# A change to a kernel

A Trainium2 kernel in raw Bass for eight cores. Each change is traced through the code before it is run; then its result is given, and at the end why.

## The inputs

From the reference program:

~~~python
kernel_name = 'mk_xattn_seq_d4_seqx_r4_e0c585'
~~~

The reference program's inputs, by name, type and shape, before any split over the cores:

~~~text
x: float32 [8, 256, 256]
ctx_1024: float32 [8, 256, 256]
mask_Bx1x1xS2_if1: int32 [8, 1, 1, 256]
mask_Bx1xSxS2_if1: int32 [8, 1, 256, 256]
L0_xattn_sa_wq: float32 [256, 256]
L0_xattn_sa_bq: float32 [256]
L0_xattn_sa_wk: float32 [256, 256]
L0_xattn_sa_bk: float32 [256]
L0_xattn_sa_wv: float32 [256, 256]
L0_xattn_sa_bv: float32 [256]
L0_xattn_sa_wo: float32 [256, 256]
L0_xattn_sa_bo: float32 [256]
L0_xattn_ca_wq: float32 [256, 256]
L0_xattn_ca_bq: float32 [256]
L0_xattn_ca_wk: float32 [256, 256]
L0_xattn_ca_bk: float32 [256]
L0_xattn_ca_wv: float32 [256, 256]
L0_xattn_ca_bv: float32 [256]
L0_xattn_ca_wo: float32 [256, 256]
L0_xattn_ca_bo: float32 [256]
L0_xattn_ffn_w1: float32 [1024, 256]
L0_xattn_ffn_b1: float32 [1024]
L0_xattn_ffn_w2: float32 [256, 1024]
L0_xattn_ffn_b2: float32 [256]
L0_xattn_ln1_g: float32 [256]
L0_xattn_ln1_b: float32 [256]
L0_xattn_ln2_g: float32 [256]
L0_xattn_ln2_b: float32 [256]
L0_xattn_ln3_g: float32 [256]
L0_xattn_ln3_b: float32 [256]
L1_xattn_e_wq: float32 [256, 256]
L1_xattn_e_wk: float32 [256, 256]
L1_xattn_e_wv: float32 [256, 256]
L1_xattn_e_wm: float32 [256, 256]
L1_xattn_e_w1: float32 [256, 512]
L1_xattn_e_w2: float32 [512, 256]
L1_xattn_e_g1: float32 [256]
L1_xattn_e_b1: float32 [256]
L1_xattn_e_g2: float32 [256]
L1_xattn_e_b2: float32 [256]
L1_xattn_d_wq0: float32 [256, 256]
L1_xattn_d_wk0: float32 [256, 256]
L1_xattn_d_wv0: float32 [256, 256]
L1_xattn_d_wm0: float32 [256, 256]
L1_xattn_d_wq1: float32 [256, 256]
L1_xattn_d_wk1: float32 [256, 256]
L1_xattn_d_wv1: float32 [256, 256]
L1_xattn_d_wm1: float32 [256, 256]
L1_xattn_d_w1: float32 [256, 512]
L1_xattn_d_w2: float32 [512, 256]
L1_xattn_d_g0: float32 [256]
L1_xattn_d_b0: float32 [256]
L1_xattn_d_g1: float32 [256]
L1_xattn_d_b1: float32 [256]
L1_xattn_d_g2: float32 [256]
L1_xattn_d_b2: float32 [256]
L2_xattn_sa_ln_g: float32 [256]
L2_xattn_sa_ln_b: float32 [256]
L2_xattn_sa_in_w: float32 [768, 256]
L2_xattn_sa_in_b: float32 [768]
L2_xattn_sa_out_w: float32 [256, 256]
L2_xattn_sa_out_b: float32 [256]
L2_xattn_ca_q_ln_g: float32 [256]
L2_xattn_ca_q_ln_b: float32 [256]
L2_xattn_ca_kv_ln_g: float32 [256]
L2_xattn_ca_kv_ln_b: float32 [256]
L2_xattn_ca_in_w: float32 [768, 256]
L2_xattn_ca_in_b: float32 [768]
L2_xattn_ca_out_w: float32 [256, 256]
L2_xattn_ca_out_b: float32 [256]
L2_xattn_moe_ln_g: float32 [256]
L2_xattn_moe_ln_b: float32 [256]
L2_xattn_router_w: float32 [8, 256]
L2_xattn_router_b: float32 [8]
L2_xattn_e_fc1_w: float32 [8, 1024, 256]
L2_xattn_e_fc1_b: float32 [8, 1024]
L2_xattn_e_fc2_w: float32 [8, 256, 1024]
L2_xattn_e_fc2_b: float32 [8, 256]
L3_xattn_mmha_wq: float32 [256, 256]
L3_xattn_mmha_wq_b: float32 [256]
L3_xattn_mmha_wk: float32 [256, 256]
L3_xattn_mmha_wk_b: float32 [256]
L3_xattn_mmha_wv: float32 [256, 256]
L3_xattn_mmha_wv_b: float32 [256]
L3_xattn_mmha_wo: float32 [256, 256]
L3_xattn_mmha_wo_b: float32 [256]
L3_xattn_mha_wq: float32 [256, 256]
L3_xattn_mha_wq_b: float32 [256]
L3_xattn_mha_wk: float32 [256, 256]
L3_xattn_mha_wk_b: float32 [256]
L3_xattn_mha_wv: float32 [256, 256]
L3_xattn_mha_wv_b: float32 [256]
L3_xattn_mha_wo: float32 [256, 256]
L3_xattn_mha_wo_b: float32 [256]
L3_xattn_ln1_g: float32 [256]
L3_xattn_ln1_b: float32 [256]
L3_xattn_ln2_g: float32 [256]
L3_xattn_ln2_b: float32 [256]
L3_xattn_ln3_g: float32 [256]
L3_xattn_ln3_b: float32 [256]
L3_xattn_ffn_w1: float32 [256, 1024]
L3_xattn_ffn_b1: float32 [1024]
L3_xattn_ffn_w2: float32 [1024, 256]
L3_xattn_ffn_b2: float32 [256]
~~~

## The kernel

This version passes the check below. Parts that the changes do not touch are left out, as marked.

~~~python
from contextlib import ExitStack
import numpy as np
import concourse.bass as bass
from concourse import mybir
F32 = mybir.dt.float32
F32R = mybir.dt.float32r
BF16 = mybir.dt.bfloat16
I32 = mybir.dt.int32
U32 = mybir.dt.uint32
ALU = mybir.AluOpType
ACT = mybir.ActivationFunctionType
AX = mybir.AxisListType
P = 128
B = 8
S = 256
# ... lines 16 to 36 left out
UNITS = ["L0s", "L0c", "L0f1", "L0f2", "L1e", "L1ef", "L1s", "L1c", "L1df", "L2s", "L2c"] + \
# ... lines 38 to 43 left out
ROWS = {"L0s": ["L0_xattn_sa_bv", "L0_xattn_sa_bo", "L0_xattn_ln1_g", "L0_xattn_ln1_b"],
# ... lines 45 to 47 left out
        "L1s": ["L1_xattn_d_g0", "L1_xattn_d_b0"], "L1c": ["L1_xattn_d_g1", "L1_xattn_d_b1"],
# ... lines 49 to 59 left out
        "@L2_xattn_sa_in_b:0", "@L2_xattn_sa_in_b:1", "@L2_xattn_ca_in_b:0", "@L2_xattn_ca_in_b:1",
        "L3_xattn_mmha_wq_b", "L3_xattn_mmha_wk_b", "L3_xattn_mha_wq_b", "L3_xattn_mha_wk_b",
        "L2_xattn_sa_ln_g", "L2_xattn_sa_ln_b", "L2_xattn_ca_q_ln_g", "L2_xattn_ca_q_ln_b",
        "L2_xattn_ca_kv_ln_g", "L2_xattn_ca_kv_ln_b", "L2_xattn_moe_ln_g", "L2_xattn_moe_ln_b",
        "L3_xattn_ln1_g", "L3_xattn_ln1_b", "L3_xattn_ln2_g", "L3_xattn_ln2_b",
        "L3_xattn_ln3_g", "L3_xattn_ln3_b"]
COFF = {}
_o = 0
for _n, _k in [(n, NF) for n in COLS] + [("L0_xattn_ffn_b1", 8), ("L3_xattn_ffn_b1", 8),
                                         ("experts", NE * FE // P), ("router_w", NF * NE), ("router_b", NE),
                                         ("iota", NE), ("key_ones", 1), ("query_ones", 1), ("even", 1), ("odd", 1), ("heads", 2 * 2 * G), ("ident", P),
                                         ("blocks", LB)]:
    COFF[_n] = _o
    _o += _k
NCOLS = _o
WARM = {
    "L0s": dict(front=0, turned=6, rows=0, columns=0, weighted=0, spread=0),
    "L0c": dict(front=4, turned=0, rows=0, columns=0, weighted=0, spread=0),
    "L2s": dict(front=20, turned=0, rows=0, columns=0, weighted=0, spread=0),
    "L2c": dict(front=0, turned=0, rows=0, columns=0, weighted=0, spread=0),
# ... lines 80 to 87 stand in the diff
    "Experts": dict(front=18, turned=4, logits=6),
}
def piece(x):
    return slice(x * PIECE, (x + 1) * PIECE)
class Mark:
    def __init__(self, sem, base):
        self.sem, self.base = sem, base
    def at(self, k):
        return self.sem, self.base + k
class Core:
    def __init__(self, nc, ctx, d):
        self.nc, self.ctx, self.d = nc, ctx, d
        sb = lambda n, s, t=F32: ctx.enter_context(nc.sbuf_tensor(n, s, t))
        def two_kinds(n, s):
            with nc.sbuf_tensor(n, s, F32) as plain:
                pass
            return plain, sb(n + "_r", s, F32R)
        self.sems, self.counts = {}, {}
        self.X = sb("X", [P, NT, D])
        self.C = sb("C", [P, NT, D])
        self.xn = sb("xn", [P, NT, D])
        self.ctx_in = sb("ctx_in", [P, NT, D])
# ... lines 110 to 163 left out
        self.psum = ctx.enter_context(nc.psum_tensor("psum", [P, 8, 512], F32))
# ... lines 165 to 173 left out
    def keep_warm(self, pe, n, bank):
        for _ in range(n):
            pe.matmul(self.psum[:, bank, :], self.ident_bf[:, :], self.still,
                      start=True, stop=True)
# ... lines 178 to 182 left out
    def bank(self, i, a=2):
# ... lines 184 to 191 left out
    def unit_ready(self, name):
        i = UINDEX[name]
        return self.unit_in[i % RING].sem, 16 * (i // RING + 1)
# ... lines 195 to 199 left out
class Turn:
    BANKS = 0, 2
    def __init__(self, c, src, ready, out, ln=None, by_tile=True, takes=1):
        self.c, self.src, self.ready, self.out, self.ln = c, src, ready, out, ln
        self.behind = [NT - 1 - t if by_tile else 0 for t in range(NT)]
        self.turned = c.mark("turned", NF)
        self.taken_a = c.mark("turn_taken_act", takes)
        self.taken_v = c.mark("turn_taken_dve", takes)
    def tensor(self, pe):
        c = self.c
        ready, last = self.ready
        pe.wait_ge(*self.taken_a.at(0))
        pe.wait_ge(*self.taken_v.at(0))
        for t in range(NT):
            pe.wait_ge(ready, last - self.behind[t])
            for f in range(NF):
                m = pe.transpose(c.psum[:, self.BANKS[f], t * P:(t + 1) * P], self.src[:, t, f * P:(f + 1) * P], c.ident)
                if t == NT - 1:
                    m.then_inc(self.turned.sem, 1)
    def scalar(self, a):
        c = self.c
        a.wait_ge(*self.turned.at(1))
# ... lines 222 to 226 left out
    def vector(self, v):
        c = self.c
        v.wait_ge(*self.turned.at(2))
# ... lines 230 to 237 left out
class SplitTurn(Turn):
    def __init__(self, c, src, ready, ln=None):
        super().__init__(c, src, ready, c.xT, ln, takes=1 if ln else 0)
        self.hi_a, self.hi_v = c.mark("turn_hi_act", 1 if ln else NF), c.mark("turn_hi_dve", 1 if ln else 0)
        self.lo = c.mark("turn_lo", NF)
    def scalar(self, a):
        c = self.c
        if self.ln:
            a.wait_ge(*self.turned.at(1))
            gain = dict(bias=c.col(self.ln[1], 0), scale=c.col(self.ln[0], 0))
# ... lines 248 to 250 left out
        for f in range(NF):
            a.wait_ge(*self.turned.at(f + 1))
            a.activation(c.xh[:, f, :], c.half(self.BANKS[f]), ACT.Copy).then_inc(self.hi_a.sem, 1)
    def vector(self, v):
        c = self.c
        if self.ln:
            v.wait_ge(*self.turned.at(NF))
# ... lines 258 to 291 left out
class Norm:
    def __init__(self, c, src, ready):
        self.c, self.src, self.from_ = c, src, ready
        self.r = Rstd(c)
        self.normed = c.mark("normed", NT)
        self.ready = self.normed.at(NT)
# ... lines 298 to 304 left out
    def apply(self, v):
        c = self.c
        v.wait_ge(*self.r.rstd.at(1))
        for t in range(NT):
            v.tensor_scalar(c.xn[:, t, :], self.src[:, t, :], c.mv[:, t, 0:1], c.rstd[:, t:t + 1],
# ... lines 310 to 313 left out
class Finish:
    def __init__(self, c, kind, layer, state, state_ready, bias, g):
# ... lines 316 to 319 left out
        self.ready = self.x_done.at(NT)
# ... lines 321 to 324 left out
    def gpsimd(self, pool):
        c = self.c
        row = self.bias if self.kind != "inner" else self.g + 1
        pool.wait_ge(*c.rows_ready(self.layer))
        pool.wait_ge(*self.from_)
        pool.wait_ge(*self.x_done.at(0))
        pool.tensor_tensor(c.xb[:, :, :], self.state[:, :, :],
                           c.row(self.layer, row).unsqueeze(1).broadcast_to([P, NT, D]), ALU.add
                           ).then_inc(self.xb.sem, 1)
# ... lines 334 to 376 left out
class Attention:
# ... lines 378 to 383 left out
    def __init__(self, c, name, state_ready, bq, bk, kind, g, mask=None, ln=None, kvT=None, kv_ready=None, by_tile=True):
        self.c, self.name, self.bq, self.bk, self.mask = c, name, bq, bk, mask
        self.cross = kvT is not None
# ... lines 387 to 389 left out
        self.norm = Norm(c, c.X, state_ready) if ln else None
        self.turn = Turn(c, c.xn if ln else c.X, self.norm.ready if ln else state_ready, c.xT, ln, by_tile)
# ... lines 392 to 412 left out
        self.fin = Finish(c, kind, name, c.X, state_ready, 1, g)
        self.ready = self.fin.ready
        c.unit_done[name] = self.fin.out_psum.at(NT)
        self.fill = None
        self.start = None
        self.next = None
# ... lines 419 to 423 left out
    def step(self, engine):
        if self.fill:
            next(self.fill[engine])
    def k_proj(self, pe, f):
        project_features(self.c, pe, self.c.half(self.K_BANK[f]), self.c.unit(self.name), NF * D, D, f, self.kvT
                         ).then_inc(self.k_psum.sem, 1)
# ... lines 430 to 432 left out
    def v_proj(self, pe, t):
        c = self.c
        w, out = c.unit(self.name), c.bank(self.V_BANK)
        for k in range(NF):
            a = 2 * NF * D + k * D
            m = pe.matmul(out[:, t, :], self.kvT[:, k, t * P:(t + 1) * P], w[:, a:a + D], start=k == 0, stop=k == NF - 1)
        if t == NT - 1:
            m.then_inc(self.v_psum.sem, 1)
    def own_values(self, pe, t):
        self.keys_there(pe, 1, 1)
        pe.wait_ge(*self.c.unit_ready(self.name))
        if self.fill:
            pe.wait_ge(*self.values_bank)
        self.v_proj(pe, t)
# ... lines 447 to 573 left out
    def values(self, pe, b, k):
# ... lines 575 to 582 left out
        if self.fill and b == self.BLOCKS // 2 and k == 0:
# ... lines 584 to 615 left out
    def product(self, pe, f):
# ... lines 617 to 619 left out
        for t in range(NT):
# ... lines 621 to 623 left out
            if f == NF - 1:
                m.then_inc(self.fin.out_psum.sem, 1)
# ... lines 626 to 634 left out
    def context_keys(self, pe, f):
        pe.wait_ge(*self.c.unit_ready(self.name))
        pe.wait_ge(*self.kv_ready)
        self.k_proj(pe, f)
    def front(self, pe):
        c = self.c
        warm = WARM[self.name]
        if self.cross:
            self.context_keys(pe, 1)
            for t in range(NT):
                self.v_proj(pe, t)
            self.stack_k(pe, 0)
        c.keep_warm(pe, warm["front"], self.GUARD_BANK)
# ... lines 648 to 652 left out
        c.keep_warm(pe, warm["turned"], self.GUARD_BANK)
        if self.start:
# ... lines 655 to 659 left out
            for f in range(NF):
                self.k_proj(pe, f)
# ... lines 662 to 665 left out
            self.start.turn_context(pe)
        else:
            pe.wait_ge(*c.unit_ready(self.name))
            self.turn.done(pe)
            for f in range(NF):
                self.q_proj(pe, f)
                if not self.cross:
                    self.k_proj(pe, f)
# ... lines 674 to 677 left out
        if self.start:
            for mark in self.start.ready:
# ... lines 680 to 687 left out
        c.keep_warm(pe, warm["rows"], self.GUARD_BANK)
        self.score_rows(pe, 4)
        self.score_rows(pe, 5)
    def middle_self(self, pe):
# ... lines 692 to 694 left out
        if self.fill:
# ... lines 696 to 704 left out
        if self.fill:
# ... lines 706 to 712 left out
        if self.fill:
# ... lines 714 to 738 left out
    def middle_cross(self, pe):
# ... lines 740 to 743 left out
        if self.fill:
# ... lines 745 to 747 left out
        else:
            self.c.keep_warm(pe, WARM[self.name]["columns"], 5)
# ... lines 750 to 783 left out
    def tensor(self, pe):
        c = self.c
        warm = WARM[self.name]
        self.front(pe)
# ... lines 788 to 802 left out
        c.keep_warm(pe, warm["weighted"], 5)
        self.sums(pe, 1, 1)
        self.product(pe, 0)
        self.spread_reciprocals(pe, 1)
        if self.next:
            self.next.context_keys(pe, 0)
        else:
            c.keep_warm(pe, warm["spread"], 5)
        self.product(pe, 1)
# ... lines 812 to 847 left out
    def scalar(self, a):
# ... lines 849 to 851 left out
        if self.norm:
            self.norm.scalar(a)
# ... lines 854 to 860 left out
        if self.start:
# ... lines 862 to 865 left out
            self.start.take_context(a)
# ... lines 867 to 883 left out
        for b in range(self.BLOCKS):
            if b >= 2:
                a.wait_ge(*self.pv.at(b - 1))
            for n in range(self.UNITS):
# ... lines 888 to 890 left out
                bias = dict(bias=c.key_bias[:, k:k + 1]) if self.mask == "keys" else {}
# ... lines 892 to 900 left out
        if self.next:
            self.next.k_split(a, 0)
        self.fin.scalar(a)
# ... lines 904 to 994 left out
    def vector(self, v):
        c = self.c
        if self.norm:
            self.norm.find(v)
            if self.cross:
                self.k_rest(v, 0)
            self.norm.apply(v)
# ... lines 1002 to 1047 left out
        if self.next and not self.next.norm:
            self.next.k_rest(v, 0)
        self.fin.vector(v)
    def gpsimd(self, pool):
        c = self.c
        if self.start:
            self.start.double_context(pool)
        pool.wait_ge(*self.maxed.at(1))
        self.fin.gpsimd(pool)
        self.step("gpsimd")
        if self.start:
            self.start.set_keys(pool)
        for layer, *which in self.ahead:
            layer.split_ahead(pool, *which)
    def sync(self, sp):
        pass
def three_pass(pe, out, lh, ll, rh, rl, first, last):
    pe.matmul(out, lh, rh, start=first, stop=False)
    pe.matmul(out, lh, rl, start=False, stop=False)
    return pe.matmul(out, ll, rh, start=False, stop=last)
class FeedForward:
    BANKS = (1, 3, 4, 5, 6, 7)
    def __init__(self, c, name, units, hi_slots, hidden, state, state_ready, b1, kind, bias, g, ln=None, full=None):
        self.full = c.hid if full is None else full
        self.hid_hi, self.hid_lo = c.tile(0), c.tile(3)
        self.banks = len(self.BANKS)
# ... lines 1074 to 1080 stand in the diff
        self.n = hidden // P
        self.w_hi, self.w_lo = c.mark("ffn_weights_hi", PIECES * len(units)), c.mark("ffn_weights_lo", PIECES * len(units))
        self.hid_psum = c.mark("hidden_psum", self.n)
        self.hi, self.lo = c.mark("hidden_hi", self.n), c.mark("hidden_lo", self.n)
        self.full_a, self.full_v = c.mark("hidden_act", self.n // 2), c.mark("hidden_dve", self.n // 2)
        self.fin = Finish(c, kind, name, state, state_ready, bias, g)
        self.ready = self.fin.ready
        c.unit_done[units[0]] = self.hid_psum.at(self.n)
        c.unit_done[units[-1]] = self.fin.out_psum.at(NT)
    def weights(self, m):
        i = UINDEX[self.units[m]] % RING
        return self.c.hi[self.hi_slots[m]], self.c.ring_lo[i]
    def split_ahead(self, pool, m):
        c = self.c
        w = c.unit(self.units[m])
        hi, lo = self.weights(m)
        pool.wait_ge(*c.unit_ready(self.units[m]))
        if self.place_left:
            pool.wait_ge(*self.place_left[m])
        for x in range(PIECES):
# ... lines 1101 to 1106 left out
    def taken(self, j):
        return (self.full_a, self.full_v)[j % 2].at(j // 2 + 1)
    def tensor(self, pe):
        c, n = self.c, self.n
        if self.fill:
            next(self.fill["tensor"])
        c.keep_warm(pe, WARM[self.name]["front"], self.BANKS[0])
        self.turn.tensor(pe)
        if self.beside:
            self.beside.turn(pe)
        c.keep_warm(pe, WARM[self.name]["turned"], self.BANKS[0])
        pe.wait_ge(*self.w_lo.at(PIECES))
        self.turn.hi_done(pe)
        wh, wl = self.weights(0)
        for j in range(n):
            if j >= self.banks:
                pe.wait_ge(*self.taken(j - self.banks))
            out = c.half(self.BANKS[j % self.banks])
            columns = [slice(k * self.hidden + j * P, k * self.hidden + (j + 1) * P) for k in range(NF)]
            for k in range(NF):
                pe.matmul(out, wh[:, columns[k]], c.xh[:, k, :], start=k == 0, stop=False)
                pe.matmul(out, wl[:, columns[k]], c.xh[:, k, :], start=False, stop=False)
            if j == 0:
                self.turn.done(pe)
# ... lines 1131 to 1145 stand in the diff
                q = slice(t * P, (t + 1) * P)
                m = three_pass(pe, c.half(2 * t), self.hid_hi[:, j, q], self.hid_lo[:, j, q], wh[:, a:a + D], wl[:, a:a + D],
                               j == 0, j == n - 1)
                if j == n - 1:
                    m.then_inc(self.fin.out_psum.sem, 1)
    def scalar(self, a):
        c = self.c
        if self.norm:
            self.norm.scalar(a)
        if self.fill:
            next(self.fill["scalar"])
        self.turn.scalar(a)
        if self.beside:
            self.beside.take(a)
        for j in range(self.n):
            a.wait_ge(*self.hid_psum.at(j + 1))
            bias = dict(bias=c.col(self.b1, j)) if self.b1 else {}
            src = c.half(self.BANKS[j % self.banks])
# ... lines 1164 to 1173 stand in the diff
        if self.norm:
            self.norm.vector(v)
        self.turn.vector(v)
        for j in range(self.n):
            if j % 2:
                v.wait_ge(*self.hi.at(j + 1))
                src = c.half(self.BANKS[j % self.banks])
                if self.b1:
                    i = v.tensor_scalar(self.full[:, j, :], src, c.col(self.b1, j), 0.0, ALU.add, ALU.max)
                else:
                    i = v.tensor_scalar(self.full[:, j, :], src, 0.0, None, ALU.max)
                i.then_inc(self.full_v.sem, 1)
# ... lines 1186 to 1193 stand in the diff
        if self.fill:
            next(self.fill["gpsimd"])
    def sync(self, sp):
        pass
class LinearAttention:
    Q, K, V, KV, MSG = (1, 2), 3, 4, 5, 6
    TURNED = 1, 3
# ... lines 1201 to 1212 stand in the diff
        self.k_psum, self.k_ex, self.k_rl, self.ke = mk(kv + "k_psum", 1), mk(kv + "k_exp", 1), mk(kv + "k_relu", 1), mk(kv + "k", 1)
        self.v_psum, self.vo, self.kv_psum, self.bd = mk(kv + "v_psum", 1), mk(kv + "v", 1), mk(kv + "kv_psum", 1), mk(kv + "blocks", 1)
        self.msg_psum, self.den, self.rcp, self.ms = mk("lin_msg_psum", 1), mk("lin_den", 1), mk("lin_rcp", 1), mk("lin_msg", NT)
        self.msg_turned, self.mt_a, self.mt_v = mk("lin_turned", NF), mk("lin_turned_act", 1), mk("lin_turned_dve", 1)
        self.fin = Finish(c, "inner", name, state, state_ready, None, g)
        self.ready = self.fin.ready
        c.unit_done[name] = self.fin.out_psum.at(NT)
        part = lambda i: c.hid[:, 2 * i:2 * i + 2, :]
        self.t_ex, self.t_rl, self.t_kex, self.t_krl = part(0), part(1), part(2), part(3)
        self.qT, self.kt, self.mT, self.vo_sb, self.bd_sb, self.kvT = c.rcp, c.on, c.y, c.vo, c.bd, c.xT
        if self.cross:
            self.t_kex, self.t_krl = c.pv_sb[:, 0, :, :], c.pv_sb[:, 1, :, :]
            self.kt, self.vo_sb, self.kvT = c.picked, c.vo_ctx, c.cT
            self.bd_sb = c.pv_sb[:, 0, :, :].rearrange("p i s -> p (i s)")[:, 0:NF * LB].rearrange("p (f n) -> p f n", f=NF)
        self.KVP = c.psum[:, self.KV, 0:NF * LB].rearrange("p (f n) -> p f n", f=NF)
        self.MSP = c.psum[:, self.MSG:self.MSG + NT, 0:NF * LB].rearrange("p t (f n) -> p t f n", f=NF)
    def k_proj(self, pe):
        project_tokens(self.c, pe, self.c.bank(self.K), self.c.unit(self.name), NF * D, self.kvT).then_inc(self.k_psum.sem, 1)
    def v_proj(self, pe):
        project_tokens(self.c, pe, self.c.bank(self.V), self.c.unit(self.name), 2 * NF * D, self.kvT).then_inc(self.v_psum.sem, 1)
    def kv(self, pe):
        pe.wait_ge(*self.ke.at(1))
        pe.wait_ge(*self.vo.at(1))
        for f in range(NF):
            for t in range(NT):
                m = pe.matmul(self.KVP[:, f, :], self.kt[:, t, f * P:(f + 1) * P], self.vo_sb[:, t, f, :], start=t == 0, stop=t == NT - 1)
        m.then_inc(self.kv_psum.sem, 1)
    def turn_context(self, pe):
        c = self.c
        pe.wait_ge(*self.context_ready)
        for f in range(NF):
            for t in range(NT):
                m = pe.transpose(c.bank(self.C_TURN)[:, f, t * P:(t + 1) * P], self.context[:, t, f * P:(f + 1) * P], c.ident)
        m.then_inc(self.c_turned.sem, 1)
    def take_context(self, a):
        a.wait_ge(*self.c_turned.at(1))
        a.activation(self.kvT[:, :, :], self.c.bank(self.C_TURN), ACT.Copy).then_inc(self.c_taken.sem, 1)
# ... lines 1250 to 1260 stand in the diff
        pe.wait_ge(*c.unit_ready(self.name))
        self.turn.done(pe)
        if not self.cross:
            self.k_proj(pe)
            self.v_proj(pe)
        for f in range(NF):
            project_features(c, pe, c.half(self.Q[f]), w, 0, D, f, c.xT).then_inc(self.q_psum.sem, 1)
# ... lines 1268 to 1281 stand in the diff
            for t in range(NT):
                m = pe.transpose(c.psum[:, self.TURNED[f], t * P:(t + 1) * P], c.z[:, t, f * P:(f + 1) * P], c.ident)
            m.then_inc(self.msg_turned.sem, 1)
        c.keep_warm(pe, WARM[self.name]["product"], self.MSG)
        for f in range(NF):
            pe.wait_ge(*(self.mt_a, self.mt_v)[f].at(1))
            for t in range(NT):
                a = 3 * NF * D + f * D
                m = pe.matmul(c.half(2 * t), self.mT[:, f, t * P:(t + 1) * P], w[:, a:a + D], start=f == 0, stop=f == NF - 1,
                              skip_group_check=True)
                if f == NF - 1:
                    m.then_inc(self.fin.out_psum.sem, 1)
    def k_parts(self, a):
        k = self.c.bank(self.K)
        a.wait_ge(*self.k_psum.at(1))
        a.activation(self.t_kex, k, ACT.Exp).then_inc(self.k_ex.sem, 1)
        a.activation(self.t_krl, k, ACT.Relu).then_inc(self.k_rl.sem, 1)
    def take_values(self, a):
        a.wait_ge(*self.v_psum.at(1))
# ... lines 1301 to 1311 stand in the diff
        for f in range(NF):
# ... lines 1313 to 1324 stand in the diff
            v.scalar_tensor_tensor(self.kt[:, :, :], self.t_kex, 1.0, self.t_krl, ALU.min, ALU.add).then_inc(self.ke.sem, 1)
        for f in range(NF):
            v.wait_ge(*self.q_ex.at(f + 1))
            v.wait_ge(*self.q_rl.at(f + 1))
# ... lines 1329 to 1336 stand in the diff
        v.reciprocal(c.lrcp[:, :, :, :], c.lden[:, :, :, :]).then_inc(self.rcp.sem, 1)
        v.wait_ge(*self.rcp.at(1))
        for t in range(NT):
            v.tensor_tensor(c.z[:, t, :].rearrange("p (f j d) -> p f j d", f=NF, d=LD),
                            self.MSP[:, t, :, 0:P].rearrange("p f (j d) -> p f j d", d=LD),
                            c.lrcp[:, t, :, :].unsqueeze(3).broadcast_to([P, NF, P // LD, LD]), ALU.mult
                            ).then_inc(self.ms.sem, 1)
        v.wait_ge(*self.msg_turned.at(2))
        v.tensor_copy(self.mT[:, 1, :], c.half(self.TURNED[1])).then_inc(self.mt_v.sem, 1)
        self.fin.vector(v)
    def heads_apart(self, v):
        c = self.c
        v.wait_ge(*self.kv_psum.at(1))
        blocks = c.cols[:, COFF["blocks"]:COFF["blocks"] + LB]
        v.tensor_tensor(self.bd_sb[:, :, :], self.KVP, blocks.unsqueeze(1).broadcast_to([P, NF, LB]), ALU.mult).then_inc(self.bd.sem, 1)
    def put_keys_together(self, pool):
        pool.wait_ge(*self.k_ex.at(1))
        pool.tensor_scalar(self.kt[:, :, :], self.t_kex, 1.0, None, ALU.min).then_inc(self.k_min.sem, 1)
        pool.wait_ge(*self.k_min.at(1))
# ... lines 1356 to 1364 stand in the diff
    BANK = 7
    def __init__(self, c, context_ready):
        self.c = c
        self.place_left = None
        self.bank_left = None
        self.norm = Norm(c, c.ctx_in, context_ready)
        self.turned, self.taken = c.mark("normed_context_turned", 1), c.mark("normed_context_taken", NF)
        self.ready = self.taken.at(NF)
    def turn(self, pe):
        c = self.c
        pe.wait_ge(*self.norm.ready)
        pe.wait_ge(*self.bank_left)
        for f in range(NF):
            for t in range(NT):
                m = pe.transpose(c.bank(self.BANK)[:, f, t * P:(t + 1) * P], c.xn[:, t, f * P:(f + 1) * P], c.ident)
        m.then_inc(self.turned.sem, 1)
    def take(self, a):
        c = self.c
        a.wait_ge(*self.turned.at(1))
        for f in range(NF):
            a.activation(c.ctxnT[:, f, :], c.bank(self.BANK)[:, f, :], ACT.Identity, bias=c.col("L2_xattn_ca_kv_ln_b", f),
                         scale=c.col("L2_xattn_ca_kv_ln_g", f)).then_inc(self.taken.sem, 1)
    def apply(self, v):
        v.wait_ge(*self.place_left)
        self.norm.apply(v)
class ContextLayers:
    BANK = 7
    HIDDEN = 7, 6
    STEPS = 13
    def __init__(self, c, state_ready):
        self.c, self.from_ = c, state_ready
        mk = lambda name, k: c.mark("context_" + name, k)
        self.psum, self.taken = mk("psum", self.STEPS), mk("taken", self.STEPS)
        self.exp, self.keys, self.queries = mk("exp", 2), mk("keys", 2), mk("queries", 2)
        self.den, self.rcp, self.message = mk("den", NT), mk("reciprocal", NT), mk("message", NT)
        self.stats, self.mv = mk("ln_stats", 2 * NT), mk("ln_mv", 2 * NT)
        self.log, self.rstd = mk("ln_log", 2), mk("ln_rstd", 2)
        self.xb, self.scaled, self.done = mk("plus_bias", 2), mk("scaled", 2 * NT), mk("done", 2 * NT)
        self.ready = self.done.at(2 * NT)
        self.bank = c.bank(self.BANK)
        self.norm = None
# ... lines 1406 to 1412 stand in the diff
            for t in range(NT):
                m = pe.transpose(self.bank[:, f, t * P:(t + 1) * P], src[:, t, f * P:(f + 1) * P], self.c.ident)
        m.then_inc(self.psum.sem, 1)
    def tensor(self, pe):
        c = self.c
        w, w1 = c.unit("L1e"), c.unit("L1ef")
        blocks = self.bank.rearrange("p a n -> p (a n)")[:, 0:NF * LB].rearrange("p (f n) -> p f n", f=NF)
        pe.wait_ge(*self.from_)
        self.turn(pe, c.C, 1)
        yield
        pe.wait_ge(*c.unit_ready("L1e"))
        pe.wait_ge(*self.taken.at(1))
        project_tokens(c, pe, self.bank, w, NF * D, c.cT).then_inc(self.psum.sem, 1)
        yield
        pe.wait_ge(*self.taken.at(2))
        project_tokens(c, pe, self.bank, w, 2 * NF * D, c.cT).then_inc(self.psum.sem, 1)
        yield
        pe.wait_ge(*self.taken.at(3))
        for f in range(NF):
# ... lines 1432 to 1434 left out
        pe.wait_ge(*self.taken.at(4))
# ... lines 1436 to 1441 left out
        pe.wait_ge(*self.queries.at(2))
        for t in range(NT):
            pe.wait_ge(*self.taken.at(5 + t))
# ... lines 1445 to 1448 left out
        pe.wait_ge(*self.taken.at(7))
        self.turn(pe, c.xn, 8)
        yield
        pe.wait_ge(*self.taken.at(8))
# ... lines 1453 to 1462 left out
        pe.wait_ge(*self.taken.at(9))
# ... lines 1464 to 1467 left out
        pe.wait_ge(*c.unit_ready("L1ef"))
        hidden = 4 * P
        pe.wait_ge(*self.taken.at(10))
# ... lines 1471 to 1475 left out
        pe.wait_ge(*self.taken.at(12))
        pe.wait_ge(*self.norm.ready)
# ... lines 1478 to 1483 left out
    def take(self, a, out, n, func=ACT.Copy):
        a.wait_ge(*self.psum.at(n))
        a.activation(out, self.bank, func).then_inc(self.taken.sem, 1)
    def scalar(self, a):
# ... lines 1488 to 1495 left out
        a.activation(c.vo[:, :, :, 0:P], self.bank.rearrange("p t (f n) -> p t f n", f=NF), ACT.Copy).then_inc(self.taken.sem, 1)
# ... lines 1497 to 1515 left out
        self.norm.norm.scalar(a)
        yield
        yield
        for j in range(2):
            a.wait_ge(*self.psum.at(11 + j))
            a.activation(c.hid[:, 2 * j:2 * j + 2, :], c.bank(self.HIDDEN[j]), ACT.Relu).then_inc(self.taken.sem, 1)
# ... lines 1522 to 1531 left out
    def vector(self, v):
# ... lines 1533 to 1536 left out
        psum = self.bank.rearrange("p a n -> p (a n)")[:, 0:NF * LB].rearrange("p (f n) -> p f n", f=NF)
        blocks = c.cols[:, COFF["blocks"]:COFF["blocks"] + LB]
        v.tensor_tensor(c.bd[:, :, :], psum, blocks.unsqueeze(1).broadcast_to([P, NF, LB]), ALU.mult).then_inc(self.taken.sem, 1)
        yield
        for t in range(NT):
# ... lines 1542 to 1546 left out
            v.tensor_tensor(c.xn[:, t, :].rearrange("p (f j d) -> p f j d", f=NF, d=LD),
                            psum[:, :, 0:P].rearrange("p f (j d) -> p f j d", d=LD),
                            c.lrcp[:, t, :, :].unsqueeze(3).broadcast_to([P, NF, P // LD, LD]), ALU.mult
                            ).then_inc(self.taken.sem, 1)
# ... lines 1551 to 1558 left out
        self.norm.norm.find(v)
        yield
        self.norm.apply(v)
# ... lines 1562 to 1566 left out
    def moments(self, v, i):
        c = self.c
        v.wait_ge(*self.taken.at((9, 13)[i]))
# ... lines 1570 to 1574 left out
    def end(self, v, i):
# ... lines 1576 to 1578 left out
        v.wait_ge(*c.rows_ready(layer))
        for t in range(NT):
            v.scalar_tensor_tensor(self.y[i][:, t, :], self.y[i][:, t, :], c.ctx_mv[:, t, 0:1], c.row(layer, 0),
                                   ALU.subtract, ALU.mult).then_inc(self.scaled.sem, 1)
        v.wait_ge(*self.scaled.at(NT * (i + 1)))
        v.wait_ge(*self.rstd.at(i + 1))
        v.wait_ge(*self.xb.at(i + 1))
        for t in range(NT):
            v.scalar_tensor_tensor(c.C[:, t, :], self.y[i][:, t, :], c.ctx_rstd[:, t:t + 1], self.plus[i][:, t, :],
                                   ALU.mult, ALU.add).then_inc(self.done.sem, 1)
    def gpsimd(self, pool):
        for i, (out, mark) in enumerate(((self.kt, self.keys), (self.qT, self.queries))):
            pool.wait_ge(*self.exp.at(i + 1))
            pool.wait_ge(*self.taken.at(2 * i + 2))
            pool.tensor_scalar(out, self.exps, 1.0, None, ALU.min).then_inc(mark.sem, 1)
            pool.wait_ge(*mark.at(1))
            pool.tensor_tensor(out, out, self.relus, ALU.add).then_inc(mark.sem, 1)
        yield
        c = self.c
        for i, layer in enumerate(("L1e", "L1ef")):
# ... lines 1599 to 1604 stand in the diff
                               ).then_inc(self.xb.sem, 1)
            yield
class Experts:
    NB = FE // P // 2
    BANKS = (3, 4, 5, 1)
    LAST_OUT = 0, 2
    OUT = 6
    AHEAD = HI_SLOTS // 2
    def __init__(self, c, state_ready, ln):
        self.c = c
        self.norm = Norm(c, c.X, state_ready)
        self.turn = Turn(c, c.xn, self.norm.ready, c.hT, ln)
        mk = c.mark
        self.x_hi, self.x_lo = mk("moe_x_hi", 1), mk("moe_x_lo", 1)
        self.lg_psum, self.step, self.top = mk("logits_psum", 1), mk("gate_step", 10), mk("gate_top", 2 * NT)
        self.gate_exp, self.gate_turned, self.gateT = mk("gate_exp", 1), mk("gate_turned", 1), mk("gate_rows", 1)
        self.bias_psum = mk("expert_bias_psum", 1)
        n = NE * self.NB
        self.hid_psum, self.gelu = mk("expert_hidden_psum", n), mk("gelu", 2 * n)
        self.hid_hi, self.hid_lo = mk("expert_hidden_hi", n), mk("expert_hidden_lo", n)
# ... lines 1625 to 1627 left out
        self.ready = self.mixed.at(NT * (NE + 1))
# ... lines 1629 to 1648 left out
    def make_hi(self, eng, copy, e, m):
# ... lines 1650 to 1652 left out
        eng.wait_ge(*c.unit_ready(f"E{e}{m + 1}"))
        eng.wait_ge(*self.place_left(e, m))
        copy(hi[:, :], w[:, :]).then_inc(self.hi_done[m][who].sem, 1)
    def make_lo(self, eng, e, m, at=slice(0, UNIT)):
# ... lines 1657 to 1659 left out
        eng.wait_ge(*self.c.unit_ready(f"E{e}{m + 1}"))
        eng.tensor_tensor(lo[:, at], w[:, at], hi[:, at].bitcast(F32), ALU.subtract).then_inc(self.lo_done[m][who].sem, 1)
    def split_ahead(self, pool, e, m):
        who_hi, n_hi, who_lo, n_lo = self.plan[e, m]
        w, lo, hi = self.unit(e, m)
        pool.wait_ge(*self.c.unit_ready(f"E{e}{m + 1}"))
# ... lines 1666 to 1709 left out
    def tensor(self, pe):
        c = self.c
        c.keep_warm(pe, WARM["Experts"]["front"], self.OUT)
        self.turn.tensor(pe)
        c.keep_warm(pe, WARM["Experts"]["turned"], self.OUT)
# ... lines 1715 to 1721 left out
        c.keep_warm(pe, WARM["Experts"]["logits"], self.OUT)
# ... lines 1723 to 1739 left out
    def scalar(self, a):
        c = self.c
        self.norm.scalar(a)
# ... lines 1743 to 1775 left out
    def vector(self, v):
        c = self.c
        self.norm.vector(v)
# ... lines 1779 to 1830 left out
    def gpsimd(self, pool):
        for e in range(self.AHEAD, NE):
            for m in range(2):
                if self.plan[e, m][2] == "pool":
                    for x in range(PIECES):
                        self.make_lo(pool, e, m, piece(x))
        pool.wait_ge(self.lo_done[1]["pool"].sem, self.plan[NE - 1, 1][3])
        pool.wait_ge(*self.out.at(NE - 1))
        for x in range(PIECES):
            pool.memset(self.c.other_half(0)[:, piece(x)], 0.0).then_inc(self.zeros.sem, 1)
        pool.wait_ge(*self.zeros.at(PIECES))
    def sync(self, sp):
        pass
def program(nc, d):
    with ExitStack() as ctx:
# ... lines 1846 to 1868 left out
        first_in = [c.mark(f"first_{n}_in", 16) for n in ("queries", "keys")]
        x_in, cols_in, ctx_in = c.mark("x_in", 16), c.mark("cols_in", 16), c.mark("context_in", 16)
# ... lines 1871 to 1886 left out
        def load_rows(sp, i):
            name = RLAYERS[i]
            if i >= ROW_SLOTS:
                sp.wait_ge(*layers[RLAYERS[i - ROW_SLOTS]].ready)
# ... lines 1891 to 1894 left out
        class Start:
            def sync(self, sp):
# ... lines 1897 to 1903 left out
                sp.dma_start(c.ctx_in[:, :, :], d["ctx"]).then_inc(ctx_in.sem, 16)
# ... lines 1905 to 1915 left out
            def tensor(self, pe):
                pe.wait_ge(*set_up.at(1))
                for _ in range(WARM["start"]):
# ... lines 1919 to 1928 left out
            def gpsimd(self, pool):
                pool.memset(c.sel[:, :, :, :].bitcast(F32), 0.0).then_inc(sel_zero.sem, 1)
                pool.wait_ge(*sel_zero.at(1))
                for i in range(2):
                    pool.memset(c.other_half(i), 0.0).then_inc(zeros.sem, 1)
                    pool.wait_ge(*zeros.at(i + 1))
                pool.memset(c.vx[:, :, :, :, :], 1.0).then_inc(zeros.sem, 1)
                for i in range(2):
                    pool.memset(c.negb[i][:, :, :, :], 0.0).then_inc(zeros.sem, 1)
                for vo in (c.vo, c.vo_ctx):
                    pool.memset(vo[:, :, :, P:LB], 1.0).then_inc(zeros.sem, 1)
                pool.dma_start(causal[0], d["causal_q"]).then_inc(causal_in.sem, 16)
                pool.dma_start(causal[1], d["causal_k"]).then_inc(causal_in.sem, 16)
                pool.dma_start(c.b2[:, :], d["b2"]).then_inc(c.b2_in.sem, 16)
# ... lines 1943 to 1956 left out
            def turn_context(self, pe):
                pe.wait_ge(*ctx_in.at(16))
                for f in range(NF):
                    for t in range(NT):
                        m = pe.transpose(c.bank(1)[:, f, t * P:(t + 1) * P], c.ctx_in[:, t, f * P:(f + 1) * P], c.ident)
                m.then_inc(ctx_turned.sem, 1)
            def take_context(self, a):
                a.wait_ge(*ctx_turned.at(1))
                a.activation(c.ctxT[:, :, :], c.bank(1), ACT.Copy).then_inc(ctx_taken.sem, 1)
            def double_context(self, pool):
                pool.wait_ge(*ctx_in.at(16))
                pool.tensor_tensor(c.C[:, :, :], c.ctx_in[:, :, :], c.ctx_in[:, :, :], ALU.add).then_inc(doubled.sem, 1)
# ... lines 1969 to 1977 left out
        l0s = add(Attention(c, "L0s", x_in.at(16), "L0_xattn_sa_bq", "L0_xattn_sa_bk", "post", 2, mask="self", by_tile=False))
        ctxn = ContextNorm(c, ctx_taken.at(1))
        l0c = add(Attention(c, "L0c", l0s.ready, "L0_xattn_ca_bq", "L0_xattn_ca_bk", "post", 2, mask="keys",
                            kvT=c.ctxT, kv_ready=ctx_taken.at(1)))
        l0s.next, l0s.start = l0c, start
        start.first_ready = [m.at(16) for m in first_in]
        start.cast = ident_set.at(1)
        start.selected = [m.at(3) for m in sel_set]
        start.ready = (mask_set.at(1), zeros.at(7), ctx_taken.at(1))
        start.columns_ready = mask_set.at(2)
        context = ContextLayers(c, doubled.at(1))
        l0f = add(FeedForward(c, "L0f", ("L0f1", "L0f2"), (0, 1), 1024, c.X, l0c.ready, "L0_xattn_ffn_b1", "post", 0, 1, full=c.hid_l0))
        fill = dict.fromkeys(("tensor", "scalar", "vector", "gpsimd"))
        l0s.fill_left, l0c.fill_left = context.taken.at(7), context.taken.at(10)
        l0s.values_bank = context.taken.at(2)
        l0s.fill = l0c.fill = l0f.fill = fill
        l0f.banks -= 1
        context.norm = l0f.beside = ctxn
        ctxn.place_left = context.taken.at(8)
# ... lines 1997 to 2003 stand in the diff
        l2c = add(Attention(c, "L2c", l2s.ready, "@L2_xattn_ca_in_b:0", "@L2_xattn_ca_in_b:1", "pre", 0,
                            ln=ln("L2_xattn_ca_q_ln"), kvT=c.ctxnT, kv_ready=ctxn.ready))
        l2s.next = l2c
        moe = add(Experts(c, l2c.ready, ln("L2_xattn_moe_ln")))
        l3s = add(Attention(c, "L3s", moe.ready, "L3_xattn_mmha_wq_b", "L3_xattn_mmha_wk_b", "pre", 0, mask="causal",
                            ln=ln("L3_xattn_ln1")))
        l3c = add(Attention(c, "L3c", l3s.ready, "L3_xattn_mha_wq_b", "L3_xattn_mha_wk_b", "pre", 0,
                            ln=ln("L3_xattn_ln2"), kvT=c.ctxT, kv_ready=ctx_taken.at(1)))
        l3s.next = l3c
        l3s.zeros = moe.zeros.at(PIECES)
        l3f = add(FeedForward(c, "L3f", ("L3f1", "L3f2"), (0, 1), 1024, c.X, l3c.ready, "L3_xattn_ffn_b1", "pre", 0, 0,
                              ln=ln("L3_xattn_ln3")))
        stored = c.mark("stored", 16 * NT)
        l0s.ahead = [(l0f, 0), (l0f, 1)]
        l2s.ahead = [(moe, 0, 0), (moe, 0, 1)]
        l2c.ahead = [(moe, 1, 0), (moe, 1, 1)]
        l3s.ahead = [(l3f, 0), (l3f, 1)]
        l3f.place_left = [moe.out.at(NE - 1)] * 2
        layers.update({"L0s": l0s, "L0c": l0c, "L0f": l0f, "L1e": context, "L1ef": context, "L1s": l1s, "L1c": l1c,
                       "L1df": l1df, "L2s": l2s, "L2c": l2c, "L3s": l3s, "L3c": l3c, "L3f": l3f})
        with nc.Block() as block:
            @block.sync
            def _(sp):
# ... lines 2027 to 2043 left out
                for t in range(NT):
                    sp.wait_ge(*l3f.fin.x_done.at(t + 1))
# ... lines 2046 to 2048 left out
            def _(pe):
                fill["tensor"] = context.tensor(pe)
# ... lines 2051 to 2055 left out
            def _(a):
                fill["scalar"] = context.scalar(a)
# ... lines 2058 to 2060 left out
            def _(v):
                fill["vector"] = context.vector(v)
# ... lines 2063 to 2065 left out
            def _(pool):
                fill["gpsimd"] = context.gpsimd(pool)
                for s in stages:
                    s.gpsimd(pool)
                    if s is l1s:
# ... lines 2071 to 2142 left out
~~~

## The check

Each version is built for the chip and then run in the instruction-level simulator with its race detector on. The run must end, and the outputs must be finite and agree with the reference within bounds. A version can fail by a data race, a semaphore race, a deadlock, NaN or inf, wrong values, a read of memory that it has not written, or a refusal by the build. The simulator fills memory that was never written with NaN and refuses most reads of bytes that still belong to an earlier tile. The race detector takes semaphore waits and drains, with what follows from them, as order. Queue order serves between TensorE's matmuls and transposes, except in the row-tile case below; on another engine it does not order a compute instruction's write after an earlier compute instruction's read, whatever the distance. It also counts as data races, when nothing orders them, two engines on one PSUM bank and 32-partition quadrant, reads included; two matmuls from different row tiles of one tiling mode into one bank and quadrant; and two Pool instructions in which different Q7 cores both read or both write the same 16 partitions, the cores being counted from each operand's start partition. A wait on an engine's compute instruction covers its earlier compute instructions. Most reads of SBUF or PSUM bytes last written under another tensor's name are refused, padding included.

## Change 1, to the kernel above

~~~diff
--- before.py
+++ after.py
@@ -80,8 +80,8 @@
     "L3s": dict(front=12, turned=0, rows=0, columns=0, weighted=0, spread=0),
     "L3c": dict(front=0, turned=0, rows=0, columns=0, weighted=0, spread=0),
     "L0f": dict(front=1, turned=1),
-    "L1s": dict(front=3, turned=2, queries=2, message=6, product=1),
-    "L1c": dict(front=11, turned=3, queries=6, message=6, product=1),
+    "L1s": dict(front=1, turned=2, queries=1, message=1, product=1),
+    "L1c": dict(front=3, turned=3, queries=6, message=6, product=1),
     "L1df": dict(front=12, turned=3),
     "L3f": dict(front=14, turned=4),
     "start": 7,
@@ -1074,7 +1074,6 @@
         self.place_left = None
         self.fill = None
         self.beside = None
-        self.after = None
         self.c, self.name, self.units, self.hi_slots, self.hidden, self.b1 = c, name, units, hi_slots, hidden, b1
         self.norm = Norm(c, state, state_ready) if ln else None
         self.turn = SplitTurn(c, c.xn if ln else state, self.norm.ready if ln else state_ready, ln)
@@ -1131,15 +1130,11 @@
             for k in range(NF):
                 m = pe.matmul(out, wh[:, columns[k]], c.xl[:, k, :], start=False, stop=k == NF - 1)
             m.then_inc(self.hid_psum.sem, 1)
-        if self.fill:
-            next(self.fill["tensor"])
         one = len(self.units) == 1
         pe.wait_ge(*self.w_lo.at(PIECES * len(self.units)))
         wh, wl = self.weights(len(self.units) - 1)
         off = NF * self.hidden if one else 0
         for j in range(n):
-            if self.after and j == n - 1:
-                self.after.turn_context(pe)
             pe.wait_ge(*self.lo.at(j + 1))
             a = off + j * D
             for t in range(NT):
@@ -1164,10 +1159,6 @@
             a.activation(self.hid_hi[:, j, :], src, ACT.Relu, **bias).then_inc(self.hi.sem, 1)
             if j % 2 == 0:
                 a.activation(self.full[:, j, :], src, ACT.Relu, **bias).then_inc(self.full_a.sem, 1)
-        if self.fill:
-            next(self.fill["scalar"])
-        if self.after:
-            self.after.take_context(a)
         self.fin.scalar(a)
     def vector(self, v):
         c = self.c
@@ -1186,8 +1177,6 @@
             v.wait_ge(*self.taken(j))
             v.tensor_tensor(self.hid_lo[:, j, :], self.full[:, j, :], self.hid_hi[:, j, :].bitcast(F32), ALU.subtract
                             ).then_inc(self.lo.sem, 1)
-        if self.fill:
-            next(self.fill["vector"])
         self.fin.vector(v)
     def gpsimd(self, pool):
         self.fin.gpsimd(pool)
@@ -1201,12 +1190,13 @@
     def __init__(self, c, name, state, state_ready, g, context=None, context_ready=None):
         self.c, self.name = c, name
         self.next = None
+        self.fill = self.bank_left = None
         self.turn = Turn(c, state, state_ready, c.xT)
         self.cross = context is not None
         mk = c.mark
         if self.cross:
             self.context, self.context_ready = context, context_ready
-            self.C_TURN, self.K, self.V, self.KV = 7, 6, 5, 4
+            self.C_TURN, self.K, self.V, self.KV = 0, 4, 5, 3
             self.c_turned, self.c_taken, self.k_min = mk("lin_context_turned", 1), mk("lin_context_taken", 1), mk("lin_k_min", 1)
         self.q_psum, self.q_ex, self.q_rl, self.qe = (mk("lin_" + n, NF) for n in ("q_psum", "q_exp", "q_relu", "q"))
         kv = "lin_context_" if self.cross else "lin_"
@@ -1250,11 +1240,11 @@
     def tensor(self, pe):
         c = self.c
         w = c.unit(self.name)
-        if self.next:
-            pe.wait_ge(*c.unit_ready(self.next.name))
-            pe.wait_ge(*self.next.c_taken.at(1))
-            self.next.k_proj(pe)
-            self.next.v_proj(pe)
+        if self.fill:
+            next(self.fill["tensor"])
+        if self.cross:
+            self.v_proj(pe)
+            self.kv(pe)
         c.keep_warm(pe, WARM[self.name]["front"], self.MSG + 1)
         self.turn.tensor(pe)
         c.keep_warm(pe, WARM[self.name]["turned"], self.MSG + 1)
@@ -1268,14 +1258,20 @@
         if not self.cross:
             self.kv(pe)
         if self.next:
-            self.next.kv(pe)
+            self.next.turn_context(pe)
         c.keep_warm(pe, WARM[self.name]["queries"], self.MSG)
         pe.wait_ge(*self.qe.at(NF))
         pe.wait_ge(*self.bd.at(1))
+        if self.fill:
+            pe.wait_ge(*self.bank_left)
         for t in range(NT):
             for f in range(NF):
                 m = pe.matmul(self.MSP[:, t, f, :], self.qT[:, f, t * P:(t + 1) * P], self.bd_sb[:, f, :], start=True, stop=True)
         m.then_inc(self.msg_psum.sem, 1)
+        if self.next:
+            pe.wait_ge(*c.unit_ready(self.next.name))
+            pe.wait_ge(*self.next.c_taken.at(1))
+            self.next.k_proj(pe)
         c.keep_warm(pe, WARM[self.name]["message"], self.TURNED[0])
         pe.wait_ge(*self.ms.at(NT))
         for f in range(NF):
@@ -1301,11 +1297,11 @@
         a.activation(self.vo_sb[:, :, :, 0:P], self.c.bank(self.V).rearrange("p t (f n) -> p t f n", f=NF), ACT.Copy).then_inc(self.vo.sem, 1)
     def scalar(self, a):
         c = self.c
-        if self.next:
-            self.next.k_parts(a)
+        if self.cross:
+            self.take_values(a)
         self.turn.scalar(a)
-        if self.next:
-            self.next.take_values(a)
+        if self.fill:
+            next(self.fill["scalar"])
         if not self.cross:
             self.k_parts(a)
             self.take_values(a)
@@ -1313,12 +1309,20 @@
             a.wait_ge(*self.q_psum.at(f + 1))
             a.activation(self.t_ex[:, f, :], c.half(self.Q[f]), ACT.Exp).then_inc(self.q_ex.sem, 1)
             a.activation(self.t_rl[:, f, :], c.half(self.Q[f]), ACT.Relu).then_inc(self.q_rl.sem, 1)
+        if self.next:
+            self.next.take_context(a)
         a.wait_ge(*self.msg_turned.at(1))
         a.activation(self.mT[:, 0, :], c.half(self.TURNED[0]), ACT.Copy).then_inc(self.mt_a.sem, 1)
+        if self.next:
+            self.next.k_parts(a)
         self.fin.scalar(a)
     def vector(self, v):
         c = self.c
         self.turn.vector(v)
+        if self.fill:
+            next(self.fill["vector"])
+        if self.cross:
+            self.heads_apart(v)
         if not self.cross:
             v.wait_ge(*self.k_ex.at(1))
             v.wait_ge(*self.k_rl.at(1))
@@ -1329,8 +1333,6 @@
             v.scalar_tensor_tensor(self.qT[:, f, :], self.t_ex[:, f, :], 1.0, self.t_rl[:, f, :], ALU.min, ALU.add).then_inc(self.qe.sem, 1)
         if not self.cross:
             self.heads_apart(v)
-        if self.next:
-            self.next.heads_apart(v)
         v.wait_ge(*self.msg_psum.at(1))
         v.tensor_scalar(c.lden[:, :, :, :], self.MSP[:, :, :, P:LB], 1e-6, None, ALU.add).then_inc(self.den.sem, 1)
         v.wait_ge(*self.den.at(1))
@@ -1356,9 +1358,9 @@
         pool.wait_ge(*self.k_rl.at(1))
         pool.tensor_tensor(self.kt[:, :, :], self.kt[:, :, :], self.t_krl, ALU.add).then_inc(self.ke.sem, 1)
     def gpsimd(self, pool):
+        self.fin.gpsimd(pool)
         if self.next:
             self.next.put_keys_together(pool)
-        self.fin.gpsimd(pool)
     def sync(self, sp):
         pass
 class ContextNorm:
@@ -1406,7 +1408,7 @@
         slot = [c.hid[:, 2 * i:2 * i + 2, :] for i in range(4)]
         self.exps, self.relus, self.kt, self.qT = slot
         self.mT = slot[0]
-        self.y, self.plus = (slot[1], slot[2]), (slot[2], slot[3])
+        self.y, self.plus = (slot[1], c.xn[:, :, :]), (slot[2], c.ctx_in[:, :, :])
         c.unit_done["L1e"], c.unit_done["L1ef"] = self.psum.at(9), self.psum.at(13)
     def turn(self, pe, src, n):
         for f in range(NF):
@@ -1599,6 +1601,7 @@
             pool.wait_ge(*c.rows_ready(layer))
             if i:
                 pool.wait_ge(*self.done.at(NT))
+                pool.wait_ge(*self.norm.norm.ready)
             else:
                 pool.wait_ge(*self.taken.at(5))
             pool.tensor_tensor(self.plus[i], c.C[:, :, :], c.row(layer, 1).unsqueeze(1).broadcast_to([P, NT, D]), ALU.add
@@ -1997,7 +2000,8 @@
         ctxn.bank_left = context.taken.at(11)
         l1s = add(LinearAttention(c, "L1s", c.X, l0f.ready, 0))
         l1c = add(LinearAttention(c, "L1c", c.X, l1s.ready, 0, context=c.C, context_ready=context.ready))
-        l1s.next = l0f.after = l1c
+        l1s.next = l1c
+        l1s.fill, l1s.bank_left = fill, context.taken.at(context.STEPS)
         l1df = add(FeedForward(c, "L1df", ("L1df",), (3,), 512, c.X, l1c.ready, None, "inner", None, 0))
         l2s = add(Attention(c, "L2s", l1df.ready, "@L2_xattn_sa_in_b:0", "@L2_xattn_sa_in_b:1", "pre", 0,
                             ln=ln("L2_xattn_sa_ln")))
~~~

### Trace

1. The hunks, in order.
 - WARM: L1s becomes front=1, turned=2, queries=1, message=1, product=1. L1c front goes from 11 to 3.
 - FeedForward drops `self.after`, the second `next(self.fill["tensor"])`, the second scalar `next`, the only vector `next`, and the `turn_context` and `take_context` calls.
 - LinearAttention.__init__ adds `self.fill = self.bank_left = None`. The cross banks become C_TURN 0, K 4, V 5, KV 3 (they were 7, 6, 5, 4).
 - LinearAttention.tensor takes one fill step at the start. A cross layer runs `v_proj` and `kv` itself. `next.turn_context` moves into L1s, a wait on `bank_left` is added there, and `next.k_proj` moves to after `msg_psum`.
 - scalar and vector: fill steps after `turn`, with `take_context`, `k_parts`, `take_values` and `heads_apart` moved.
 - gpsimd: `fin.gpsimd` now comes before `put_keys_together`.
 - ContextLayers: y[1] becomes `c.xn` and plus[1] becomes `c.ctx_in`. The pool gains a wait on `norm.norm.ready` for i=1.
 - program: `l1s.fill` is set, and `l1s.bank_left = context.taken.at(context.STEPS)`, STEPS = 13.

2. The WARM counts only set how many `keep_warm` matmuls are issued. Each of them writes `self.psum[:, bank, :]` whole, with `start=True`. L1s front=1 and turned=2 are not zero, so the banks they hit matter in step 4.

3. Which context step moves to L1s on TensorE? The tail of `context.tensor` is `pe.wait_ge(*self.taken.at(12))`, then `pe.wait_ge(*self.norm.ready)`, then the left-out matmuls. `context.norm = l0f.beside = ctxn`, so that wait is on `ctxn.taken` at NF. ctxn's transposes are issued by `self.beside.turn(pe)` inside L0f, after L0f's first `next`. TensorE cannot meet the `norm.ready` wait before issuing them, so this tail was the second L0f `next`, the one removed. It now runs as the first thing in L1s.tensor and carries product 13: `c.unit_done["L1ef"]` is `psum.at(13)`.

4. Which bank holds product 13? The matmul lines 1478 to 1483 are left out. `ContextLayers.BANK = 7`, `self.bank = c.bank(self.BANK)`, and `take` reads `self.bank`. The wait on `ctxn.ready` points the same way: ContextNorm also has BANK = 7, and its reads of bank 7 must end before the product lands. Hidden banks 7 and 6 belong to psum 11 and 12, freed by `taken.at(12)`. The printed lines therefore put product 13 in bank 7.

5. The order on TensorE in L1s is now:
 - fill step: product 13 into bank 7, psum semaphore to 13;
 - `if self.cross` is false for L1s;
 - `c.keep_warm(pe, 1, self.MSG + 1)`, and MSG = 6, so bank 7;
 - `self.turn.tensor(pe)`, banks 0 and 2;
 - `c.keep_warm(pe, 2, self.MSG + 1)`, bank 7 again.
 Does anything between product 13 and these matmuls wait for the reader? `turn.tensor` waits on `taken_a.at(0)`, `taken_v.at(0)` and L0f's state readiness. The last comes from L0f's `fin`, which no longer follows the context's last take. The first wait on `taken.at(13)` is `pe.wait_ge(*self.bank_left)`, after kv and the queries warm-up. It comes too late for both front and turned.

6. The reader: ScalarE runs `self.turn.scalar(a)` and then `next(self.fill["scalar"])`, whose last part follows psum 13 and raises taken to 13 (`moments` waits on `self.taken.at((9, 13)[i])`). `turn.scalar` waits on `turned.at(1)`, an increment issued after the front warm-up matmul. The front matmul is therefore complete before the read and has already overwritten product 13. The two turned matmuls are issued after the transposes, and nothing orders them with the ScalarE read of bank 7. TensorE writing while ScalarE reads one bank and quadrant is a PSUM collision; the Trainium skill's PSUM page asks for a semaphore by bank × quadrant.

7. How was this ordered before? L1s.tensor began with `pe.wait_ge(*self.next.c_taken.at(1))`. `take_context` followed `turn_context`, which waits on `context_ready = done.at(2 * NT)`, and that lies after taken 13. The removed wait protected bank 7. Its new place is after `msg_psum`, which does not cover the warm-ups.

8. Could the product be in bank 6 instead? The queries warm-up on bank 6 comes after `kv`, which waits on `vo`. `take_values` follows the fill step on ScalarE, so bank 6 would be clean. That would be the escape, but `self.bank` and `take` name bank 7.

9. Cross banks. C_TURN 0 is written after L1s's `turn.done`. Before the final products write `c.half(0)`, TensorE waits on `c_taken.at(1)`. K 4: ScalarE's read of V 4 ends with `vo`, awaited in `kv`. V 5 in L1c: the KVP read ends with `bd`, awaited before the message. KV 3: the TURNED[1] copy ends with `mt_v`, awaited before the last product. These close.

10. Deadlock? `turn_context` waits on `context.ready`, which needs the vector fill (after `turn.vector`), the scalar fill (after `turn.scalar`) and the pool's second `plus`, issued in L0f. The visible edges have no ring. L1c's `kv` needs `ke` from the pool: `k_parts` in L1s scalar comes first, and `fin.gpsimd` ahead of it waits only on L1s inputs. No cycle is seen.

11. The moved buffers. y[1] = xn: its earlier reader is ctxn's transpose, before product 13 in the TensorE queue, so the wait on psum 13 covers it. plus[1] = ctx_in: the last reader is the context norm, covered by `pool.wait_ge(*self.norm.norm.ready)`. L1s writing `hid` follows psum 13 on ScalarE, so the hidden tiles have been read by then. `heads_apart` in L1c writes bd_sb over t_kex after `kv_psum`, which follows `ke`. These close.

12. Weighing. The turned warm-ups in bank 7 against ScalarE's take of product 13 have no ordering on any schedule, and the front warm-up also destroys the product. The detector should report the unordered accesses before any comparison of values, so a data race is forecast, with wrong values behind it. The remaining doubt is the left-out bank of product 13.

Verdict before the run: it fails with a data race (chance of passing: 8 in 100).

### Result

The version failed with a data race.

~~~text
PsumBankConflict: PSUM bank conflict (core 0): Activation READ(psum) and the earlier PE WRITE(psum) both use PSUM bank 7, partitions 0-31, and nothing orders them: the earlier instruction is PE instruction #610 and engine Activation is only synchronized with PE instructions through #607.
Prior Instruction I-1025 :  PE Matmult out=[dt.float32@psum_set+3584:[[4096, 128], [1, 512]]] in=[dt.bfloat16@ident_bf_set:[[128, 128], [0, 4], [1, 128]], dt.bfloat16@ident_bf_set:[[128, 128], [1, 128]]] start_tensor_calc=True stop_tensor_calc=True tile_size=(128, 128) tile_position=(0, 0) 
Current Instruction I-3736 : ACT Activation wait:S[context_psum]>=13 out=[dt.float32@xn_set:[[512, 128], [1, 512]]] in=[dt.float32@psum_set+3584:[[4096, 128], [1, 512]], 0, 1, 0] func=ActivationFunctionType.Copy  update:S[context_taken]++1
~~~

## Trying a fix

Step 6 found it: #610 is the second `turned` warm-up, in bank 7, and #607 is the transpose behind `turned.at(1)`. The refused read waits for `context_psum` 13. The front warm-up overwrites that product too, so both calls must leave `self.MSG + 1`.

~~~diff
--- before.py
+++ after.py
@@ -1246,7 +1246,7 @@
             self.v_proj(pe)
             self.kv(pe)
-        c.keep_warm(pe, WARM[self.name]["front"], self.MSG + 1)
+        c.keep_warm(pe, WARM[self.name]["front"], self.MSG)
         self.turn.tensor(pe)
-        c.keep_warm(pe, WARM[self.name]["turned"], self.MSG + 1)
+        c.keep_warm(pe, WARM[self.name]["turned"], self.MSG)
         pe.wait_ge(*c.unit_ready(self.name))
         self.turn.done(pe)
~~~

Bank 6 is free in both layers: before L1s, TensorE has waited for `taken.at(12)` and L0f's last `lo`; before L1c, for `ms.at(NT)`. Product 13 then stays alone in bank 7 until `bank_left`. The new risk is a likely left-out reader of bank 6. A second fault in the moved banks or buffers, or a deadlock behind this stop, weighs more, though the printed waits close those. Chance of passing: 84 in 100.

The patched version passed the check.

The pass confirms that moving both warm-ups to `self.MSG` ends the conflict, and that no fault hid behind it in the simulator; the patched version was not run on a chip. The patch cures the fault, adds no wait and gives up no part of the change. It also moves L1c's warm-ups, whose old bank no run showed at fault. The front line was not tested alone.

## Why change 1 failed

The deciding rule, from the message and the Trainium skill's PSUM page, is that two engines on one bank and quadrant need ordering. Before the change, `self.after.turn_context(pe)` in L0f waited for `context.ready` before L1s warmed bank 7, and L1s.tensor also waited on `c_taken`. A chip would be harmed: a possible collision, and a product lost in any case (not run).

The trace in hindsight. The forecast was right, by the true cause. Steps 5 and 6 decided it, and both hold; step 7 named the lost wait correctly. Step 4 inferred bank 7 for product 13, because the matmul lines are left out; `psum_set+3584` settles it and rules out the escape of step 8. Step 3 also rests partly on left-out lines. Step 6's second fault, the front matmul overwriting the product, is not in the message, and the patched version does not have it, since front moves to bank 6 too. The pass of the patched version bears out steps 9 to 11 in the simulator only.

To carry over. When a change moves a background step into another layer, list every access of that layer to the step's PSUM bank and quadrants, warm-up matmuls included, and check that each is ordered either before the step's first write there or after its last reader.
